# A change to a kernel

A Trainium2 kernel in raw Bass. Each change is traced through the code before it is run; then its result is given, and at the end why.

## The inputs

From the reference program:

~~~python
kernel_name = 'mk_xattn_ffn_d1_seqx_r4_08d96b'
~~~

The reference program's inputs, by name, type and shape:

~~~text
x: float32 [16, 256, 256]
ctx_1024: float32 [16, 256, 256]
L0_xattn_w_q: float32 [256, 256]
L0_xattn_w_k: float32 [256, 256]
L0_xattn_w_v: float32 [256, 256]
L0_xattn_w_o: float32 [256, 256]
L0_ffn_q_node_w: float32 [15, 256]
L0_ffn_q_node_b: float32 [15]
L0_ffn_q_w1: float32 [16, 256, 64]
L0_ffn_q_b1: float32 [16, 64]
L0_ffn_q_w2: float32 [16, 64, 256]
L0_ffn_q_b2: float32 [16, 256]
L0_ffn_k_node_w: float32 [15, 256]
L0_ffn_k_node_b: float32 [15]
L0_ffn_k_w1: float32 [16, 256, 64]
L0_ffn_k_b1: float32 [16, 64]
L0_ffn_k_w2: float32 [16, 64, 256]
L0_ffn_k_b2: float32 [16, 256]
L0_ffn_v_node_w: float32 [15, 256]
L0_ffn_v_node_b: float32 [15]
L0_ffn_v_w1: float32 [16, 256, 64]
L0_ffn_v_b1: float32 [16, 64]
L0_ffn_v_w2: float32 [16, 64, 256]
L0_ffn_v_b2: float32 [16, 256]
~~~

## The kernel

This version passes the check below. Parts that the changes do not touch are left out, as marked.

~~~python
from contextlib import ExitStack
import concourse.bass as bass
import numpy as np
from concourse import mybir
FP, BF, FR, I32 = mybir.dt.float32, mybir.dt.bfloat16, mybir.dt.float32r, mybir.dt.int32
ALU, ACT, AX = mybir.AluOpType, mybir.ActivationFunctionType, mybir.AxisListType
P = 128
NB, S, D = 16, 256, 256
T = S // P
C = D // P
NH = 16
DK = D // NH
HQ = 32 // DK
PARTS = 4
KS = PARTS * DK
KM = KS + 2
TREES, LEAVES, NODES, HID = 3, 16, 15, 64
TL = TREES * LEAVES
RUN = P
NTOK = NB * S
BLOCKS = (NTOK - LEAVES) // RUN + LEAVES
BLOCKS += -BLOCKS % 8
ROWS = BLOCKS * RUN
EPS = 1e-5
NEG = -3.0e38
SC = DK ** -0.5
SC2 = D ** -0.5
PAIRS = NH // 2
STACKS = 5
LAG = 3
U = 4
UP = 4
PAIRB = BLOCKS // 2
W2, B1 = C * HID, C * HID + D
WROW = B1 + 1
HORDER = [8 * c + 2 * g + par for c in range(C) for par in range(HQ) for g in range(4)]
def build(nc, x, ctxT, wqT, wkT, wvT, woT, nodeT, nodeb, leafw, out):
    ctx = ExitStack()
    scope = ExitStack()
    with ctx:
        def sb(name, shape, dt=FP, at=ctx):
            return at.enter_context(nc.sbuf_tensor(name, shape, dt))
        def sem(name):
            return ctx.enter_context(nc.semaphore(name))
        def sems(name, n=2):
            return [sem(f"{name}{i}") for i in range(n)]
        xs_dram = [nc.dram_tensor(f"xs_dram{t}", [ROWS, D], FP, kind="Internal").ap() for t in range(TREES)]
        parts_dram = [nc.dram_tensor(f"parts_dram{i}", [2, C, 2, P, S], FP, kind="Internal").ap() for i in range(2)]
        ys_dram = [nc.dram_tensor(f"ys_dram{t}", [ROWS, D], FP, kind="Internal").ap() for t in range(TREES)]
        x1_dram = nc.dram_tensor("x1_dram", [NTOK, D], FP, kind="Internal").ap()
        ident = sb("ident", [P, P])
        identb = sb("identb", [P, P], BF)
        mask2 = sb("mask2", [P, 2 * P], BF)
        trib = sb("trib", [P, P], BF)
        onesb = sb("onesb", [P, P], BF)
        xn2 = sb("xn2", [P, NB, T * D])
        onehot = sb("onehot", [P, NB, T * TL], BF)
        rank = sb("rank", [P, NB, T * TREES])
        count = sb("count", [P, TL])
        PAD = LEAVES // 2
        run = [sb(f"run{i}", [P, TREES, PAD + LEAVES]) for i in range(5)]
        count_i = [sb(f"count_i{i}", [P, TREES, LEAVES], I32) for i in range(3)]
        place = sb("place", [P, NB * T * TREES], I32)
        blockleaf = sb("blockleaf", [P, TREES * BLOCKS], I32)
        pairs = [ctx.enter_context(nc.psum_tensor(f"banks{i}", [P, 2, 512], FP)) for i in range(4)]
        banks = [pairs[i // 2][:, i % 2, :] for i in range(8)]
        def at(name, shape, dt=FP):
            return sb(name, shape, dt, scope)
        wq, wk, wv, wo = (at(n, [P, C, D]) for n in ("wq", "wk", "wv", "wo"))
        ndT = at("ndT", [P, C, TREES * NODES])
        ndb = at("ndb", [P, T, TREES * NODES])
        zero = at("zero", [P, D])
        xt = [at(f"xt{i}", [P, T, D]) for i in range(2)]
        ct = [at(f"ct{i}", [P, C, S]) for i in range(2)]
        xr = [at(f"xr{i}", [P, T, D]) for i in range(2)]
        xn = [at(f"xn{i}", [P, T, D]) for i in range(2)]
        xnT = at("xnT", [P, C * S])
        q_hi, q_lo, k_hi, k_lo = ([at(f"{n}{i}", [P, C, S], FR) for i in range(2)]
                                  for n in ("q_hi", "q_lo", "k_hi", "k_lo"))
        q4 = [at(f"q4{i}", [KM, NH, S], FR) for i in range(2)]
        k4 = [at(f"k4{i}", [KM, NH, S], FR) for i in range(2)]
        vp = [at(f"vp{i}", [P, T, NH, 32]) for i in range(2)]
        pt = at("pt", [P, NH, 384])
        mneg = [at(f"mneg{i}", [P, T, NH]) for i in range(2)]
        m_hi, m_lo = at("m_hi", [NH, S], FR), at("m_lo", [NH, S], FR)
        nd = [at(f"nd{i}", [P, C * S]) for i in range(HQ)]
        rden = [at(f"rden{i}", [P, T * C * 4]) for i in range(HQ)]
        arow = at("arow", [P, T, D])
        aT = at("aT", [P, C * S])
        x1 = [at(f"x1{i}", [P, T, D]) for i in range(2)]
        xn2s = [at(f"xn2s{i}", [P, T, D]) for i in range(2)]
        xn2T = at("xn2T", [P, C * S])
        st1, st2 = at("st1", [P, T, 6]), at("st2", [P, T, 6])
        mv1, mv2 = at("mv1", [P, T, 2]), at("mv2", [P, T, 2])
        ve1, ve2, rs1, rs2 = (at(n, [P, T]) for n in ("ve1", "ve2", "rs1", "rs2"))
        mhalf = at("mhalf", [P, T])
        sc = at("sc", [P, T, TREES * NODES])
        g2 = at("g2", [P, T * TREES, NODES, 2])
        l2, l3 = at("l2", [P, T * TREES, 4]), at("l3", [P, T * TREES, 8])
        oh = [at(f"oh{i}", [P, T * TREES * LEAVES], BF) for i in range(2)]
        rk = at("rk", [P, T, TL])
        rp = at("rp", [P, T, TL])
        scope.close()
        wb = [sb(f"wb{i}", [P, 2, WROW]) for i in range(UP)]
        xb = [sb(f"xb{i}", [P, 2, D]) for i in range(UP)]
        xbT = [sb(f"xbT{i}", [P, C, 2, P]) for i in range(2)]
        hT = [[sb(f"hT{i}_{e}", [HID + 1, P]) for e in range(2)] for i in range(2)]
        yb = [sb(f"yb{i}", [P, 2, D]) for i in range(UP)]
        iota_i = sb("iota_i", [P, BLOCKS], I32)
        q_all = sb("q_all", [P, NB, T * D])
        ffn = ExitStack()
        wl = sb("wl", [P, TL, WROW], FP, ffn)
        iota_b = sb("iota_b", [P, BLOCKS], FP, ffn)
        offs = sb("offs", [P, TREES, LEAVES], FP, ffn)
        tmp_p = sb("tmp_p", [P, NB * T, TL], FP, ffn)
        placef = sb("placef", [P, NB * T, TREES], FP, ffn)
        cmp_b = sb("cmp_b", [P, TREES, BLOCKS, LEAVES], FP, ffn)
        leaff = sb("leaff", [P, TREES * BLOCKS], FP, ffn)
        ffn.close()
        pidx = [sb(f"pidx{i}", [P, T * TREES], I32) for i in range(U)]
        k_all = xn2
        qr, kr, vr = ([sb(f"{n}{i}", [P, T, D]) for i in range(U)] for n in ("qr", "kr", "vr"))
        qT, kT = ([sb(f"{n}{i}", [P, C * S]) for i in range(2)] for n in ("qT", "kT"))
        pr = [sb(f"pr{i}", [P, T, S]) for i in range(2)]
        prT = [sb(f"prT{i}", [P, T, S]) for i in range(2)]
        m2, mb2, sum2, rsum2 = ([sb(f"{n}{i}", [P, T]) for i in range(2)]
                                for n in ("m2", "mb2", "sum2", "rsum2"))
        x1r = [sb(f"x1r{i}", [P, T, D]) for i in range(U)]
        res = [sb(f"res{i}", [P, T, D]) for i in range(U)]
        consts, weights = sem("consts"), sem("weights")
        wt_late = sems("wt_late", TREES)
        x_in, c_in, xr_in = sems("x_in"), sems("c_in"), sems("xr_in")
        zeroed = sem("zeroed")
        (stats1, aggr1, var1, rstd1, xn_done, xnT_ps, xnT_sb, q_ps, qh_sb, ql_sb, k_ps, kh_sb, kl_sb,
         v_ps, v_sb, s_ps, max_sb, mT_ps, mh_sb, ml_sb, st_ps, exp_sb, sel_sb, pv_ps, nd_sb, ndT_ps, rden_sb, a_sb, aT_ps, aT_sb,
         wo_ps, x1_sb, stats2, aggr2, var2, rstd2, xn2_sb, xn2_kept, xn2T_ps, xn2T_sb, node_ps, sc_sb,
         g_step, lvl2, lvl3, oh_sb, oh_kept, rank_ps, rk_sb, rp_sb, rank_kept, count_up) = (
            sem(n) for n in
            ("stats1 aggr1 var1 rstd1 xn_done xnT_ps xnT_sb q_ps qh_sb ql_sb k_ps kh_sb kl_sb "
             "v_ps v_sb s_ps max_sb mT_ps mh_sb ml_sb st_ps exp_sb sel_sb pv_ps nd_sb ndT_ps rden_sb a_sb aT_ps aT_sb "
             "wo_ps x1_sb stats2 aggr2 var2 rstd2 xn2_sb xn2_kept xn2T_ps xn2T_sb node_ps sc_sb "
             "g_step lvl2 lvl3 oh_sb oh_kept rank_ps rk_sb rp_sb rank_kept count_up").split())
        stacked = [sems(f"stacked_r{r}_") for r in range(4)]
        unloaded = sems("unloaded")
        passed = sem("passed")
        m_row, k_ones = sem("m_row"), sem("k_ones")
        x1_out = sems("x1_out")
        route, iotas, placed, leaves = sem("route"), sem("iotas"), sem("placed"), sem("leaves")
        scat = sems("scat", TREES)
        (xbT_ps, xbT_sb, h_ps, h_sb, y_ps, y_sb, w_cp, hT_one) = (
            sem(n) for n in "xbT_ps xbT_sb h_ps h_sb y_ps y_sb w_cp hT_one".split())
        xb_in, y_out = sems("xb_in", UP), sems("y_out", UP)
        q_in, k_in = sem("q_in"), sem("k_in")
        qk_in, v_in = sems("qk_in", U), sems("v_in", U)
        (idx_cp, tq_ps, qT_sb, tk_ps, kT_sb, s2_ps, m2_sb, mb2_sb, e2_sb, rs2_sb, pT_ps, pT_sb, o_ps,
         res_sb) = (sem(n) for n in ("idx_cp tq_ps qT_sb tk_ps kT_sb s2_ps m2_sb mb2_sb e2_sb rs2_sb "
                                     "pT_ps pT_sb o_ps res_sb").split())
        x1r_in, r_out = sems("x1r_in", U), sems("r_out", U)
        def ge(eng, semaphore, value):
            if not isinstance(value, int) or value > 0:
                eng.wait_ge(semaphore, value)
        def apart(eng):
            eng.sem_inc(passed)
        def pipeline(step, eng):
            for b in range(-3, 6):
                step(b, b // 2, b % 2)
            with eng.Fori(3, NB // 2 - 2) as i:
                for u in range(2):
                    step(i * 2 + u, i, u)
            for b in range(NB - 4, NB + 3):
                step(b, b // 2, b % 2)
        def has(b, k):
            return not isinstance(b, int) or 0 <= b + k < NB
        def upto(b, k):
            return min(b + k + 1, NB) if isinstance(b, int) else b + (k + 1)
        def ge_edge(eng, semaphore, b, k):
            if isinstance(b, int):
                ge(eng, semaphore, upto(b, k))
        NCONST = 17
# ... lines 180 to 182 left out
        def _(sp):
            def load_x(b, s):
                ge(sp, xn_done, T * (b - 1))
                sp.dma_start(xt[s][:], x[bass.ds(b * S, S), :].rearrange("(t p) d -> p t d", p=P)).then_inc(x_in[s], 16)
            def load_c(b, s):
                ge(sp, v_ps, b - 1)
                sp.dma_start(ct[s][:], ctxT[bass.ds(b * D, D), :].rearrange("(c p) k -> p c k", p=P)).then_inc(c_in[s], 16)
            def load_xr(b, s):
                ge(sp, x1_sb, b - 1)
                sp.dma_start(xr[s][:], x[bass.ds(b * S, S), :].rearrange("(t p) d -> p t d", p=P)).then_inc(xr_in[s], 16)
            def unload(b, n, s, m):
                hi, lo, hi_sem, lo_sem = ((q_hi, q_lo, qh_sb, ql_sb), (k_hi, k_lo, kh_sb, kl_sb))[m]
                if m == 0:
                    for r in range(4):
                        ge(sp, stacked[r][s], 16 * STACKS * n)
                sp.wait_ge(hi_sem, b + 1)
                sp.wait_ge(lo_sem, b + 1)
                for r, part in enumerate((hi, lo)):
                    sp.dma_start(parts_dram[s][m, :, r].rearrange("c p k -> p c k"), part[s][:].bitcast(FP)).then_inc(unloaded[s], 16)
            def stack(b, s, r, ms=(0, 1)):
                ge(sp, st_ps, PAIRS * (b - 2) + 2 * r + 2)
                c, par = r // HQ, r % HQ
                hs = slice(4 * r, 4 * r + 4)
                def rows(m, r0, r1):
                    return parts_dram[s][m, c, r0:r1].rearrange("r (d h e) k -> (r d) h e k", h=4, e=HQ)[:, :, par, :]
                for m, full, at_row, src in ((0, q4, 0, rows(0, 0, 2)), (0, q4, 2, rows(0, 1, 2)), (0, q4, 3, rows(0, 0, 1)),
                                             (1, k4, 0, rows(1, 0, 2)), (1, k4, 2, rows(1, 0, 2))):
                    if m in ms:
                        sp.dma_start(full[s][DK * at_row:DK * at_row + src.shape[0], hs, :].bitcast(FP), src).then_inc(stacked[r][s], 16)
            def step(b, n, u):
                early = isinstance(b, int) and b == -3
                if has(b, 3) and not early:
                    load_x(b + 3, 1 - u)
                if has(b, 1):
                    stack(b + 1, 1 - u, 2)
                if has(b, 1):
                    stack(b + 1, 1 - u, 3)
                if has(b, 2):
                    unload(b + 2, n + 1, u, 0)
                if has(b, 1):
                    k = ROWS // NB
                    for tree in range(TREES):
                        sp.dma_start(xs_dram[tree][bass.ds((b + 1) * k, k), :].rearrange("(p r) d -> p r d", p=P),
                                     zero[:].unsqueeze(1).to_broadcast([P, k // P, D])).then_inc(zeroed, 16)
                if has(b, -1):
                    load_xr(b - 1, 1 - u)
                if has(b, -2):
                    ge(sp, x1_sb, b - 1)
                    sp.dma_start(x1_dram[bass.ds((b - 2) * S, S), :].rearrange("(t p) d -> p t d", p=P),
                                 x1[u][:]).then_inc(x1_out[u], 16)
                if has(b, 2):
                    sp.wait_ge(unloaded[u], 64 * (n + 1) + 32)
                    unload(b + 2, n + 1, u, 1)
                    stack(b + 2, u, 0, ms=(0,))
                    sp.wait_ge(unloaded[u], 64 * (n + 2))
                    stack(b + 2, u, 0, ms=(1,))
                if has(b, 3) and not early:
                    load_c(b + 3, 1 - u)
                if has(b, 2):
                    stack(b + 2, u, 1)
            load_x(0, 0)
            load_c(0, 0)
            sp.wait_ge(consts, NCONST)
            pipeline(step, sp)
            sp.wait_ge(count_up, NB)
            sp.wait_ge(xn2_kept, NB)
            for s in range(2):
                sp.wait_ge(x1_out[s], 16 * (NB // 2))
            sp.wait_ge(zeroed, 16 * NB * TREES)
            for t in range(TREES):
                sp.dma_start(wl[:, t * LEAVES:(t + 1) * LEAVES, :], leafw[t]).then_inc(wt_late[t], 16)
            def pair_rows(ap, g):
                return ap[bass.ds(g * 2 * RUN, 2 * RUN), :].rearrange("(o p) d -> p o d", p=P)
            def load_pair(tree, i, w):
                g = i * UP + w
                ge(sp, xbT_ps, g + 1 - UP)
                sp.dma_start(xb[w][:], pair_rows(xs_dram[tree], g - tree * PAIRB)).then_inc(xb_in[w], 16)
            def store_pair(tree, i, w):
                g = i * UP + w
                sp.wait_ge(y_sb, g + 1)
                sp.dma_start(pair_rows(ys_dram[tree], g - tree * PAIRB), yb[w][:]).then_inc(y_out[w], 16)
            K = PAIRB // UP
            for tree in range(TREES):
                sp.wait_ge(scat[tree], 16 * NB * T)
                for w in range(UP):
                    load_pair(tree, tree * K, w)
                    if tree > 0:
                        store_pair(tree - 1, tree * K - 1, w)
                with sp.Fori(tree * K + 1, (tree + 1) * K) as i:
                    for w in range(UP):
                        load_pair(tree, i, w)
                        store_pair(tree, i - 1, w)
            for w in range(UP):
                store_pair(TREES - 1, TREES * K - 1, w)
            def rows(ap, b):
                return ap[bass.ds(b * S, S), :].rearrange("(t p) d -> p t d", p=P)
            def load_qk(i, u):
                b = i * U + u
                ge(sp, tq_ps, b - U + 1)
                ge(sp, tk_ps, b - U + 1)
                for dst, src in ((qr, q_all), (kr, k_all)):
                    sp.dma_start(dst[u][:].rearrange("p t d -> p (t d)"),
                                 src[:, bass.ds(b, 1), :].rearrange("p o n -> p (o n)")).then_inc(qk_in[u], 16)
            def load_x1r(i, u):
                b = i * U + u
                ge(sp, res_sb, T * (b - U + 1))
                sp.dma_start(x1r[u][:], rows(x1_dram, b)).then_inc(x1r_in[u], 16)
            def store_final(i, u):
                b = i * U + u
                sp.wait_ge(res_sb, T * (b + 1))
                sp.dma_start(rows(out, b), res[u][:]).then_inc(r_out[u], 16)
            sp.wait_ge(y_sb, TREES * PAIRB)
            sp.wait_ge(q_in, 16 * NB * T)
            sp.wait_ge(k_in, 16 * NB * T)
            for u in range(U):
                load_qk(0, u)
                load_x1r(0, u)
            with sp.Fori(1, NB // U) as i:
# ... lines 301 to 310 left out
        def _(pe):
            mm = nc.tensor.matmul
            def project(ps, w, actT):
                for o in range(C):
                    for c in range(C):
                        last = mm(ps[:, o * S:o * S + S], w[:, c, o * P:o * P + P], actT(c),
                                  start=(c == 0), stop=(c == C - 1))
                return last
            def scores(b, n, u, j):
                if j % 2 == 0:
                    pe.wait_ge(stacked[j // 2][1 - u], 16 * STACKS * (n + 1 + u))
                ge(pe, max_sb, PAIRS * (b + 1) + j)
                for e in range(2):
                    t, ps, q, k = 2 * j + e, S_BANKS[:, e, :], q4[1 - u], k4[1 - u]
                    mm(ps[:, 0:S], q[0:KS, t, P:S], k[0:KS, t, :], start=True, stop=False)
                    mm(ps[:, S:S + P], q[0:KS, t, 0:P], k[0:KS, t, 0:P], start=False, stop=False)
                for e in range(2):
                    last = mm(S_BANKS[:, e, P:S + P], identb[:], mask2[:], start=False, stop=True)
                last.then_inc(s_ps, 1)
            def scores_T(b, u, p):
                if p == 0:
                    pe.wait_ge(m_row, 32 * (b + 1))
                    if isinstance(b, int) and b in (0, 1):
                        pe.wait_ge(k_ones, b + 1)
                ge(pe, exp_sb, PAIRS * b + p)
                for e in range(2):
                    t, ps, q, k = 2 * p + e, ST_BANKS[:, e, :], q4[u], k4[u]
                    mm(ps[:, 0:S], k[0:KM, t, 0:P], q[0:KM, t, :], start=True, stop=True)
                    last = mm(ps[:, S:S + P], k[0:KM, t, P:S], q[0:KM, t, P:S], start=True, stop=True)
                last.then_inc(st_ps, 1)
# ... lines 341 to 355 left out
            def rows_of(b, par):
                pe.wait_ge(nd_sb, HQ * (b - 1) + par + 1)
                for t in range(T):
                    for c in range(C):
                        last = nc.tensor.transpose(W_BANKS[par][:, (t * C + c) * P:(t * C + c) * P + P],
                                                   nd[par][:, c * S + t * P:c * S + t * P + P], ident[:])
                last.then_inc(ndT_ps, 1)
# ... lines 363 to 462 left out
            G = TREES * PAIRB
            def block_T(i, u):
                g = i * UP + u
                pe.wait_ge(xb_in[u], 16 * (i + 1))
                ge(pe, xbT_sb, g - 1)
                for c in range(C):
                    for e in range(2):
                        at0 = (c * 2 + e) * P
                        last = nc.tensor.transpose(banks[u % 2][:, at0:at0 + P], xb[u][:, e, c * P:c * P + P], ident[:])
                last.then_inc(xbT_ps, 1)
            def block_h(i, u):
                g = i * UP + u
                pe.wait_ge(xbT_sb, g + 1)
                pe.wait_ge(w_cp, 2 * (g + 1))
                ge(pe, h_sb, 2 * (g - 1))
                for c in range(C):
                    for e in range(2):
                        last = mm(banks[2 + u % 2][e * HID:(e + 1) * HID, 0:P], wb[u][:, e, c * HID:c * HID + HID],
                                  xbT[u % 2][:, c, e, :], start=(c == 0), stop=(c == C - 1))
                last.then_inc(h_ps, 1)
            def block_out(i, u):
                g = i * UP + u
                pe.wait_ge(h_sb, 2 * (g + 1))
                ge(pe, y_sb, g - 1)
                for e in range(2):
                    last = mm(banks[4 + u % 2][:, e * D:e * D + D], hT[u % 2][e][:], wb[u][0:HID + 1, e, W2:W2 + D],
                              start=True, stop=True)
                last.then_inc(y_ps, 1)
            def blocks(i, more):
                for u in range(UP):
                    if u + 2 < UP or more:
                        block_T(i + (u + 2) // UP, (u + 2) % UP)
                    if u + 1 < UP or more:
                        block_h(i + (u + 1) // UP, (u + 1) % UP)
                    block_out(i, u)
# ... lines 498 to 506 left out
            def transposes(i, u):
                b = i * U + u
                pe.wait_ge(qk_in[u], 32 * (i + 1))
                for ps, src, done, free in ((banks[0], qr[u], tq_ps, qT_sb), (banks[1], kr[u], tk_ps, kT_sb)):
                    ge(pe, free, b)
                    for t in range(T):
                        for c in range(C):
                            last = nc.tensor.transpose(ps[:, c * S + t * P:c * S + t * P + P],
                                                       src[:, t, c * P:c * P + P], ident[:])
                    last.then_inc(done, 1)
            def scores(i, u):
                b, w = i * U + u, u % 2
                pe.wait_ge(qT_sb, b + 1)
                pe.wait_ge(kT_sb, b + 1)
                ge(pe, e2_sb, T * (b - 1))
                for t in range(T):
                    for c in range(C):
                        last = mm(banks[2 + w][:, t * S:t * S + S], qT[w][:, c * S + t * P:c * S + t * P + P],
                                  kT[w][:, c * S:c * S + S], start=(c == 0), stop=(c == C - 1))
                last.then_inc(s2_ps, 1)
            def probs_T(i, u):
                b, w = i * U + u, u % 2
                pe.wait_ge(e2_sb, T * (b + 1))
                ge(pe, pT_sb, b - 1)
                for qt in range(T):
                    for kt in range(T):
                        last = nc.tensor.transpose(banks[4 + w][:, kt * S + qt * P:kt * S + qt * P + P],
                                                   pr[w][:, qt, kt * P:kt * P + P], ident[:])
                last.then_inc(pT_ps, 1)
            def values(i, u):
                b, w = i * U + u, u % 2
                pe.wait_ge(pT_sb, b + 1)
                pe.wait_ge(v_in[u], 32 * (i + 1))
                ge(pe, res_sb, T * (b - 1))
                for t in range(T):
                    for kt in range(T):
                        last = mm(banks[6 + w][:, t * D:t * D + D], prT[w][:, kt, t * P:t * P + P], vr[u][:, kt, :],
                                  start=(kt == 0), stop=(kt == T - 1))
                last.then_inc(o_ps, 1)
            def finals(i, more):
                for u in range(U):
                    if u + 2 < U or more:
                        transposes(i + (u + 2) // U, (u + 2) % U)
                    probs_T(i, u)
                    if u + 1 < U or more:
                        scores(i + (u + 1) // U, (u + 1) % U)
                    values(i, u)
# ... lines 554 to 561 left out
        def _(act):
            def exps(b, p):
                act.wait_ge(st_ps, PAIRS * b + p + 1)
                if p % 2 == 0:
                    ge(act, pv_ps, 4 * (b - 1) + p // 2 + 1)
                nc.scalar.activation(pt[:, 2 * p:2 * p + 2, :], ST_BANKS[:, :, 0:S + P], ACT.Exp,
                                     scale=SC).then_inc(exp_sb, 1)
            def weighed(b, par):
                act.wait_ge(pv_ps, 4 * (b - 1) + 3 + par)
                ge(act, ndT_ps, HQ * (b - 2) + par + 1)
                nc.scalar.copy(nd[par][:], W_BANKS[par][:]).then_inc(nd_sb, 1)
            def step(b, n, u):
                for j in range(PAIRS):
# ... lines 575 to 588 left out
                    if j == 4 and has(b, 2):
                        act.wait_ge(k_ps, b + 3)
                        nc.scalar.copy(k_hi[u][:].rearrange("p c k -> p (c k)"), G7[:]).then_inc(kh_sb, 1)
                    if j == 4 and has(b, -2):
                        act.wait_ge(xn2_sb, T * (b - 1))
                        nc.scalar.copy(xn2[:, bass.ds(b - 2, 1), :],
                                       xn2s[u][:].rearrange("p t d -> p (t d)")).then_inc(xn2_kept, 1)
                    if j == 5 and has(b, -1):
                        weighed(b, 1)
                    if j == 5 and has(b, -2):
                        act.wait_ge(xn2T_ps, b - 1)
                        ge(act, node_ps, b - 2)
                        nc.scalar.copy(xn2T[:], G6[:]).then_inc(xn2T_sb, 1)
                    if j == 6 and has(b, 1):
                        act.wait_ge(v_ps, b + 2)
                        ge(act, pv_ps, 4 * b)
                        nc.scalar.copy(vp[1 - u][:].rearrange("p t h c -> p (t h) c")[:, :, 0:DK],
                                       G7[:].rearrange("p (m c) -> p m c", c=DK)).then_inc(v_sb, 1)
                    if j >= LAG and has(b, 0):
                        exps(b, j - LAG)
                    if j < LAG and has(b, -1):
                        exps(b - 1, j + PAIRS - LAG)
                    if j == 1 and has(b, 0):
                        act.wait_ge(mh_sb, b + 1)
                        act.wait_ge(ml_sb, b + 1)
                        ge(act, st_ps, PAIRS * (b - 1))
                        act.dma_start(q4[u][KS:KS + 1, :, :].bitcast(FP), m_hi[:].bitcast(FP)).then_inc(m_row, 16)
                        act.dma_start(q4[u][KS + 1:KS + 2, :, :].bitcast(FP), m_lo[:].bitcast(FP)).then_inc(m_row, 16)
            for dst, src in ((wq, wqT), (wk, wkT), (wv, wvT), (wo, woT)):
                act.dma_start(dst[:], src.rearrange("(c p) n -> p c n", p=P)).then_inc(weights, 16)
            act.dma_start(ndT[:], nodeT.rearrange("(c p) n -> p c n", p=P)).then_inc(weights, 16)
            for t in range(T):
                act.dma_start(ndb[:, t, :], nodeb.to_broadcast([P, TREES * NODES])).then_inc(weights, 16)
            pipeline(step, act)
            act.wait_ge(hT_one, 4)
            def copy_xT(i, u):
                g = i * UP + u
                act.wait_ge(xbT_ps, g + 1)
                ge(act, h_ps, g - 1)
                nc.scalar.copy(xbT[u % 2][:].rearrange("p c e k -> p (c e k)"), banks[u % 2][:]).then_inc(xbT_sb, 1)
            def relu(i, u):
                g = i * UP + u
                act.wait_ge(h_ps, g + 1)
                ge(act, y_ps, g - 1)
                for e in range(2):
                    hs = slice(e * HID, (e + 1) * HID)
                    nc.scalar.activation(hT[u % 2][e][0:HID, :], banks[2 + u % 2][hs, 0:P], ACT.Relu,
                                         bias=wb[u][hs, e, B1:B1 + 1]).then_inc(h_sb, 1)
            def copy_y(i, u):
                act.wait_ge(y_ps, i * UP + u + 1)
                ge(act, y_out[u], 16 * i)
                nc.scalar.copy(yb[u][:].rearrange("p e d -> p (e d)"), banks[4 + u % 2][:]).then_inc(y_sb, 1)
            def blocks(i, after):
                for u in range(UP):
                    if u + 2 < UP or after:
                        copy_xT(i + (u + 2) // UP, (u + 2) % UP)
                    if u + 1 < UP or after:
                        relu(i + (u + 1) // UP, (u + 1) % UP)
                    copy_y(i, u)
            copy_xT(0, 0)
            copy_xT(0, 1)
            relu(0, 0)
            blocks(0, True)
            with act.Fori(1, TREES * PAIRB // UP - 1) as i:
                blocks(i, True)
            blocks(TREES * PAIRB // UP - 1, False)
            def copy_qT(i, u):
                b = i * U + u
                act.wait_ge(tq_ps, b + 1)
                ge(act, s2_ps, b - 1)
                nc.scalar.copy(qT[u % 2][:], banks[0][:]).then_inc(qT_sb, 1)
            def exps(i, u):
                b, w = i * U + u, u % 2
                act.wait_ge(mb2_sb, b + 1)
                ge(act, pT_ps, b - 1)
                ge(act, rs2_sb, b - 1)
                for t in range(T):
                    nc.scalar.activation(pr[w][:, t, :], banks[2 + w][:, t * S:t * S + S], ACT.Exp, scale=SC2,
                                         bias=mb2[w][:, t:t + 1], accum_out=sum2[w][:, t:t + 1]).then_inc(e2_sb, 1)
            def finals(i, more):
                for u in range(U):
                    if u + 2 < U or more:
                        copy_qT(i + (u + 2) // U, (u + 2) % U)
                    if u + 1 < U or more:
                        exps(i + (u + 1) // U, (u + 1) % U)
            copy_qT(0, 0)
            exps(0, 0)
            copy_qT(0, 1)
            finals(0, True)
            with act.Fori(1, NB // U - 1) as i:
                finals(i, True)
            finals(NB // U - 1, False)
        @block.vector
        def _(v):
            def norm_in(b, n, s):
                v.wait_ge(x_in[s], 16 * (n + 1))
                for t in range(T):
                    nc.vector.bn_stats(st1[:, t, :], xt[s][:, t, :]).then_inc(stats1, 1)
                v.wait_ge(stats1, T * (b + 1))
                ge(v, rstd1, b)
                apart(v)
                for t in range(T):
                    nc.vector.bn_aggr(mv1[:, t, :], st1[:, t, :]).then_inc(aggr1, 1)
            def norm_out(b, s):
                v.wait_ge(rstd1, b + 1)
                ge(v, xnT_ps, b - 1)
                for t in range(T):
                    nc.vector.tensor_scalar(xn[s][:, t, :], xt[s][:, t, :], mv1[:, t, 0:1], rs1[:, t:t + 1],
                                            ALU.subtract, ALU.mult).then_inc(xn_done, 1)
            def divide(b, par):
                v.wait_ge(ndT_ps, HQ * (b - 1) + par + 1)
                heads = W_BANKS[par][:].rearrange("p (m c) -> p m c", c=32)
                nc.vector.reciprocal(rden[par][:], heads[:, :, DK]).then_inc(rden_sb, 1)
                v.wait_ge(rden_sb, HQ * (b - 1) + par + 1)
                ge(v, aT_ps, b - 1)
                nc.vector.tensor_tensor(arow[:].rearrange("p t (m e c) -> p (t m) e c", e=HQ, c=DK)[:, :, par, :],
                                        heads[:, :, 0:DK],
                                        rden[par][:].unsqueeze(2).to_broadcast([P, T * C * 4, DK]),
                                        ALU.mult).then_inc(a_sb, 1)
            def low_part(b, u, hi, lo, hi_sem, lo_sem):
                v.wait_ge(hi_sem, b + 3)
                nc.vector.tensor_tensor(lo[u][:].rearrange("p c k -> p (c k)"), G7[:],
                                        hi[u][:].bitcast(FP).rearrange("p c k -> p (c k)"),
                                        ALU.subtract).then_inc(lo_sem, 1)
            def residual(b, n, u):
                v.wait_ge(wo_ps, b - 1)
                v.wait_ge(xr_in[u], 16 * n)
                ge(v, x1_out[u], 16 * (n - 1))
                ge(v, xn2_sb, T * (b - 2))
                nc.vector.tensor_tensor(x1[u][:].rearrange("p t d -> p (t d)"), G7[:],
                                        xr[u][:].rearrange("p t d -> p (t d)"), ALU.add).then_inc(x1_sb, 1)
            def residual_stats(b, u):
                v.wait_ge(x1_sb, b - 1)
                for t in range(T):
                    nc.vector.bn_stats(st2[:, t, :], x1[u][:, t, :]).then_inc(stats2, 1)
                v.wait_ge(stats2, T * (b - 1))
                ge(v, rstd2, b - 2)
                apart(v)
                for t in range(T):
                    nc.vector.bn_aggr(mv2[:, t, :], st2[:, t, :]).then_inc(aggr2, 1)
            def step(b, n, u):
                for j in range(PAIRS):
# ... lines 731 to 736 left out
                    if has(b, 1):
                        v.wait_ge(s_ps, PAIRS * (b + 1) + j + 1)
                        if j == 0:
                            ge(v, mT_ps, b)
                        for t, cols in ((1, slice(0, S)), (0, slice(S, S + P))):
                            last = nc.vector.tensor_reduce(mneg[1 - u][:, t, 2 * j:2 * j + 2], S_BANKS[:, :, cols],
                                                           axis=AX.X, op=ALU.max, negate=True)
# ... lines 744 to 754 left out
                    if j == 2 and has(b, -2):
                        v.wait_ge(rstd2, b - 1)
                        ge(v, xn2T_ps, b - 3)
                        ge(v, xn2_kept, b - 3)
                        for t in range(T):
                            nc.vector.tensor_scalar(xn2s[u][:, t, :], x1[u][:, t, :], mv2[:, t, 0:1],
# ... lines 761 to 773 left out
            def tree(b, n, u):
# ... lines 775 to 782 left out
                R = T * TREES
                src = g2[:, :, 0, :]
                for lvl, (dst, done) in enumerate(((l2[:], lvl2), (l3[:], lvl3),
                                                   (oh[u][:].rearrange("p (r l) -> p r l", l=LEAVES), oh_sb))):
                    m = 2 << lvl
                    if done is oh_sb:
# ... lines 789 to 797 left out
            def ranks(b, n, u):
# ... lines 799 to 807 left out
                v.wait_ge(rp_sb, b - 2)
                nc.vector.tensor_reduce(rank[:, bass.ds(b - 3, 1), :], rp[:].rearrange("p t (r l) -> p (t r) l", l=LEAVES),
                                        axis=AX.X, op=ALU.add).then_inc(rank_kept, 1)
                nc.vector.tensor_copy(onehot[:, bass.ds(b - 3, 1), :], oh[1 - u][:]).then_inc(oh_kept, 1)
# ... lines 812 to 815 left out
            def done(ins):
                steps[0] += 1
                ins.then_inc(route, 1)
                v.wait_ge(route, steps[0])
            v.wait_ge(count_up, NB)
            v.wait_ge(rank_kept, NB)
            v.wait_ge(oh_kept, NB)
            shift = RUN.bit_length() - 1
            done(nc.vector.tensor_scalar(count_i[0][:].rearrange("p r l -> p (r l)"), count[:], float(RUN - 1), None, ALU.add))
            done(nc.vector.tensor_scalar(count_i[1][:], count_i[0][:], shift, None, ALU.logical_shift_right))
            done(nc.vector.tensor_scalar(count_i[2][:], count_i[1][:], shift, None, ALU.logical_shift_left))
            done(nc.vector.tensor_copy(run[0][:, :, PAD:], count_i[2][:]))
            for k in range(4):
                w, a, o = 1 << k, run[k], run[k + 1]
                done(nc.vector.tensor_tensor(o[:, :, PAD:], a[:, :, PAD:], a[:, :, PAD - w:PAD - w + LEAVES], ALU.add))
            done(nc.vector.tensor_tensor(offs[:], run[4][:, :, PAD:], run[0][:, :, PAD:], ALU.subtract))
            for r in range(TREES):
                ls = slice(r * LEAVES, (r + 1) * LEAVES)
                done(nc.vector.tensor_tensor(tmp_p[:, :, ls], onehot[:].rearrange("p b (t m) -> p (b t) m", t=T)[:, :, ls],
                                             offs[:, r, :].unsqueeze(1).to_broadcast([P, NB * T, LEAVES]), ALU.mult))
                done(nc.vector.tensor_reduce(placef[:, :, r], tmp_p[:, :, ls], axis=AX.X, op=ALU.add))
                nc.vector.tensor_tensor(place[:].rearrange("p (t r) -> p t r", r=TREES)[:, :, r], placef[:, :, r],
                                        rank[:].rearrange("p b (t r) -> p (b t) r", r=TREES)[:, :, r],
                                        ALU.add).then_inc(placed, 1)
            v.wait_ge(iotas, 1)
            done(nc.vector.tensor_copy(iota_b[:], iota_i[:]))
            for r in range(TREES):
                last = nc.vector.tensor_tensor(cmp_b[:, r], iota_b[:].unsqueeze(2).to_broadcast([P, BLOCKS, LEAVES]),
                                               run[4][:, r, PAD:].unsqueeze(1).to_broadcast([P, BLOCKS, LEAVES]), ALU.is_ge)
                done(last)
            done(nc.vector.tensor_reduce(leaff[:], cmp_b[:].rearrange("p r b l -> p (r b) l"), axis=AX.X, op=ALU.add))
            for r in range(TREES):
                bs = slice(r * BLOCKS, (r + 1) * BLOCKS)
                last = nc.vector.tensor_scalar(blockleaf[:, bs], leaff[:, bs], float(LEAVES - 1), float(r * LEAVES),
                                               ALU.min, ALU.add)
            last.then_inc(leaves, 1)
            for u in range(2):
                for e in range(2):
                    nc.vector.memset(hT[u][e][HID:HID + 1, :], 1.0).then_inc(hT_one, 1)
            v.wait_ge(leaves, 1)
            def take_weights(i, u):
                g = i * UP + u
                for e in range(2):
                    leaf = v.value_load(blockleaf[0:1, bass.ds(2 * g + e, 1)], min_val=0, max_val=TL - 1)
                    if e == 0:
                        ge(v, y_ps, g - UP + 1)
                    nc.vector.tensor_copy(wb[u][:, e, :], wl[:, bass.ds(leaf, 1), :].rearrange("p o n -> p (o n)")
                                          ).then_inc(w_cp, 1)
            K = PAIRB // UP
            for tree in range(TREES):
                v.wait_ge(wt_late[tree], 16)
                for u in range(UP):
                    take_weights(tree * K, u)
                with v.Fori(tree * K + 1, (tree + 1) * K) as i:
                    for u in range(UP):
                        take_weights(i, u)
            def copy_kT(i, u):
                b = i * U + u
                v.wait_ge(tk_ps, b + 1)
                ge(v, s2_ps, b - 1)
                nc.vector.tensor_copy(kT[u % 2][:], banks[1][:]).then_inc(kT_sb, 1)
            def maxima(i, u):
                b, w = i * U + u, u % 2
                v.wait_ge(s2_ps, b + 1)
                nc.vector.tensor_reduce(m2[w][:], banks[2 + w][:].rearrange("p (t k) -> p t k", t=T), axis=AX.X,
                                        op=ALU.max, negate=True).then_inc(m2_sb, 1)
                v.wait_ge(m2_sb, b + 1)
                ge(v, e2_sb, T * (b - 1))
                nc.vector.tensor_scalar(mb2[w][:], m2[w][:], SC2, None, ALU.mult).then_inc(mb2_sb, 1)
            def copy_pT(i, u):
                b, w = i * U + u, u % 2
                v.wait_ge(pT_ps, b + 1)
                ge(v, o_ps, b - 1)
                nc.vector.tensor_copy(prT[w][:].rearrange("p t k -> p (t k)"), banks[4 + w][:]).then_inc(pT_sb, 1)
                nc.vector.reciprocal(rsum2[w][:], sum2[w][:]).then_inc(rs2_sb, 1)
            def finish(i, u):
                b, w = i * U + u, u % 2
                v.wait_ge(rs2_sb, b + 1)
                v.wait_ge(o_ps, b + 1)
                v.wait_ge(x1r_in[u], 16 * (i + 1))
                ge(v, r_out[u], 16 * i)
                for t in range(T):
                    nc.vector.scalar_tensor_tensor(res[u][:, t, :], banks[6 + w][:, t * D:t * D + D],
                                                   rsum2[w][:, t:t + 1], x1r[u][:, t, :],
                                                   ALU.mult, ALU.add).then_inc(res_sb, 1)
            def finals(i, more):
                for u in range(U):
                    if u + 2 < U or more:
                        copy_kT(i + (u + 2) // U, (u + 2) % U)
                    copy_pT(i, u)
                    if u + 1 < U or more:
                        maxima(i + (u + 1) // U, (u + 1) % U)
                    finish(i, u)
            copy_kT(0, 0)
            maxima(0, 0)
            copy_kT(0, 1)
            finals(0, True)
            with v.Fori(1, NB // U - 1) as i:
# ... lines 914 to 916 left out
        def _(gp):
            pool = nc.gpsimd
            for tile, value in ((ident, 0.0), (mask2, 0.0), (trib, 1.0), (onesb, 1.0), (mhalf, -0.5), (zero, 0.0),
                                (count, 0.0), (vp[0], 1.0), (vp[1], 1.0), (run[0], 0.0), (run[1], 0.0),
                                (run[2], 0.0), (run[3], 0.0)):
                pool.memset(tile[:], value).then_inc(consts, 1)
            gp.wait_ge(consts, 13)
            pool.affine_select(out=ident[:], in_=ident[:], compare_op=ALU.not_equal, fill=1.0, base=0,
                               pattern=[[-1, P]], channel_multiplier=1).then_inc(consts, 1)
            m2v = mask2[:].rearrange("p (e k) -> p e k", e=2)
            pool.affine_select(out=m2v, in_=m2v, compare_op=ALU.is_ge, fill=NEG, base=0,
                               pattern=[[0, 2], [-1, P]], channel_multiplier=1).then_inc(consts, 1)
            pool.affine_select(out=trib[:], in_=trib[:], compare_op=ALU.is_gt, fill=0.0, base=0,
                               pattern=[[1, P]], channel_multiplier=-1).then_inc(consts, 1)
            gp.wait_ge(consts, 16)
            pool.tensor_copy(identb[:], ident[:]).then_inc(consts, 1)
            gp.wait_ge(consts, NCONST)
            def rsqrt(b, aggr, mv, ve, var_sem, rs, rstd_sem, prev_read):
                gp.wait_ge(aggr, T * (b + 1))
                ge(gp, *prev_read)
                apart(gp)
                pool.tensor_scalar(ve[:], mv[:, :, 1], EPS, None, ALU.add).then_inc(var_sem, 1)
                gp.wait_ge(var_sem, b + 1)
                pool.tensor_tensor(rs[:], ve[:], mhalf[:], ALU.pow).then_inc(rstd_sem, 1)
            def select(b, p):
                gp.wait_ge(exp_sb, PAIRS * b + p + 1)
                apart(gp)
                for cols in (slice(0, P), slice(S, S + P)):
                    dg = pt[:, 2 * p:2 * p + 2, cols]
                    last = pool.affine_select(out=dg, in_=dg, compare_op=ALU.is_ge, fill=0.0, base=0,
                                              pattern=[[0, 2], [1, P]], channel_multiplier=-1)
                last.then_inc(sel_sb, 1)
            def step(b, n, u):
                for j in range(PAIRS):
                    if j == 1 and has(b, -2):
                        rsqrt(b - 2, aggr2, mv2, ve2, var2, rs2, rstd2, (xn2_sb, T * (b - 2)))
                    if j == 4 and has(b, 3):
                        rsqrt(b + 3, aggr1, mv1, ve1, var1, rs1, rstd1, (xn_done, T * (b + 3)))
                    if j >= LAG and has(b, 0):
                        select(b, j - LAG)
                    if j < LAG and has(b, -1):
                        select(b - 1, j + PAIRS - LAG)
            pipeline(step, gp)
            gp.wait_ge(count_up, NB)
            for s in range(2):
                gp.wait_ge(x1_out[s], 16 * (NB // 2))
            pool.iota(iota_i[:], pattern=[[RUN, BLOCKS]], base=0, channel_multiplier=0).then_inc(iotas, 1)
            gp.wait_ge(zeroed, 16 * NB * TREES)
            gp.wait_ge(xn2_kept, NB)
            def scatter(tree):
                gp.wait_ge(placed, tree + 1)
                for t in range(NB * T):
                    k = t * TREES + tree
                    gp.indirect_dma_start(xs_dram[tree], bass.IndirectOffsetOnAxis(ap=place[:, k:k + 1], axis=0),
                                          xn2[:, t // T, (t % T) * D:(t % T) * D + D], None).then_inc(scat[tree], 16)
            for tree in range(TREES):
                scatter(tree)
            for tree, (rows_all, done) in enumerate(((q_all, q_in), (k_all, k_in))):
                for s in range(UP):
                    gp.wait_ge(y_out[s], 16 * (tree + 1) * PAIRB // UP)
                if rows_all is xn2:
                    for s in range(TREES):
                        gp.wait_ge(scat[s], 16 * NB * T)
                for t in range(NB * T):
                    m = t * TREES + tree
                    gp.wait_ge(y_ps, (tree + 1) * PAIRB + t * (PAIRB - 2) // (NB * T))
                    gp.indirect_dma_start(rows_all[:, t // T, (t % T) * D:(t % T) * D + D], None, ys_dram[tree],
                                          bass.IndirectOffsetOnAxis(ap=place[:, m:m + 1], axis=0)).then_inc(done, 16)
            for s in range(UP):
                gp.wait_ge(y_out[s], 16 * TREES * PAIRB // UP)
            def gather(i, u):
                b = i * U + u
                ge(gp, o_ps, b - U + 1)
                ge(gp, v_in[u], 32 * i)
                pool.tensor_copy(pidx[u][:], place[:, bass.ds(b * T * TREES, T * TREES)]).then_inc(idx_cp, 1)
                gp.wait_ge(idx_cp, b + 1)
                apart(gp)
                for t in range(T):
                    m = t * TREES + TREES - 1
                    gp.indirect_dma_start(vr[u][:, t, :], None, ys_dram[TREES - 1],
                                          bass.IndirectOffsetOnAxis(ap=pidx[u][:, m:m + 1], axis=0)
                                          ).then_inc(v_in[u], 16)
            for u in range(U):
                gather(0, u)
            with gp.Fori(1, NB // U) as i:
                for u in range(U):
                    gather(i, u)
def kernel(**a):
    import concourse.bacc as bacc
    from concourse.bass_utils import run_bass_kernel_spmd as run
    a = {k: np.asarray(v) for k, v in a.items()}
    n = {k: a[f"L0_xattn_{k}"] for k in ("w_q", "w_k", "w_v", "w_o")}
    f = {k: np.stack([a[f"L0_ffn_{t}_{k}"] for t in "qkv"]) for k in ("node_w", "node_b", "w1", "b1", "w2", "b2")}
    leafw = np.zeros((TREES, P, LEAVES, WROW), np.float32)
    leafw[:, :, :, 0:W2] = f["w1"].reshape(TREES, LEAVES, C, P, HID).transpose(0, 3, 1, 2, 4).reshape(TREES, P, LEAVES, W2)
    leafw[:, 0:HID, :, W2:B1] = f["w2"].transpose(0, 2, 1, 3)
    leafw[:, HID, :, W2:B1] = f["b2"]
    leafw[:, :, :, B1] = np.tile(f["b1"].transpose(0, 2, 1), (1, 2, 1))
    def by_dim(w):
        return w.reshape(D, C, NH // C, DK).transpose(0, 1, 3, 2).reshape(D, D)
    arrays = {
        "x": a["x"].reshape(NTOK, D),
        "ctxT": a["ctx_1024"].transpose(0, 2, 1).reshape(NB * D, S),
        "wqT": by_dim(n["w_q"].T), "wkT": by_dim(n["w_k"].T), "wvT": n["w_v"].T, "woT": n["w_o"].T,
        "nodeT": f["node_w"].reshape(TREES * NODES, D).T,
        "nodeb": f["node_b"].reshape(1, TREES * NODES),
        "leafw": leafw,
    }
    arrays = {k: np.ascontiguousarray(v) for k, v in arrays.items()}
    nc = bacc.Bacc("TRN2", target_bir_lowering=False, num_devices=1)
    args = {k: nc.dram_tensor(k, v.shape, mybir.dt.from_np(v.dtype), kind="ExternalInput").ap()
            for k, v in arrays.items()}
    out = nc.dram_tensor("out", (NTOK, D), FP, kind="ExternalOutput").ap()
    build(nc, **args, out=out)
    r = run(nc, [arrays], core_ids=[0])
    return r.results[0]["out"].reshape(NB, S, D)
~~~

## The check

Each version is built for the chip and then run in the instruction-level simulator with its race detector on. The run must end, and the outputs must be finite and agree with the reference within bounds. A version can fail by a data race, a semaphore race, a deadlock, NaN or inf, wrong values, a read of memory that it has not written, or a refusal by the build. The simulator fills memory that was never written with NaN and refuses most reads of bytes that still belong to an earlier tile. The race detector takes semaphore waits and drains, with what follows from them, as order. Queue order serves between TensorE's matmuls and transposes, except in the row-tile case below; on another engine it does not order a compute instruction's write after an earlier compute instruction's read, whatever the distance. It also counts as data races, when nothing orders them, two engines on one PSUM bank and 32-partition quadrant, reads included; two matmuls from different row tiles of one tiling mode into one bank and quadrant; and two Pool instructions in which different Q7 cores both read or both write the same 16 partitions, the cores being counted from each operand's start partition. A wait on an engine's compute instruction covers its earlier compute instructions. Most reads of SBUF or PSUM bytes last written under another tensor's name are refused, padding included.

## Change 1, to the kernel above

~~~diff
--- before.py
+++ after.py
@@ -34,7 +34,7 @@
 W2, B1 = C * HID, C * HID + D
 WROW = B1 + 1
 HORDER = [8 * c + 2 * g + par for c in range(C) for par in range(HQ) for g in range(4)]
-def build(nc, x, ctxT, wqT, wkT, wvT, woT, nodeT, nodeb, leafw, out):
+def build(nc, x, ctxT, wqT, wkT, wvT, woT, nodeT, nodeb, leafw1, leafw2, out):
     ctx = ExitStack()
     scope = ExitStack()
     with ctx:
@@ -128,7 +128,7 @@
         x1r = [sb(f"x1r{i}", [P, T, D]) for i in range(U)]
         res = [sb(f"res{i}", [P, T, D]) for i in range(U)]
         consts, weights = sem("consts"), sem("weights")
-        wt_late = sems("wt_late", TREES)
+        wt_late, w_pad = sems("wt_late", TREES), sem("w_pad")
         x_in, c_in, xr_in = sems("x_in"), sems("c_in"), sems("xr_in")
         zeroed = sem("zeroed")
         (stats1, aggr1, var1, rstd1, xn_done, xnT_ps, xnT_sb, q_ps, qh_sb, ql_sb, k_ps, kh_sb, kl_sb,
@@ -250,7 +250,10 @@
                 sp.wait_ge(x1_out[s], 16 * (NB // 2))
             sp.wait_ge(zeroed, 16 * NB * TREES)
             for t in range(TREES):
-                sp.dma_start(wl[:, t * LEAVES:(t + 1) * LEAVES, :], leafw[t]).then_inc(wt_late[t], 16)
+                ts = slice(t * LEAVES, (t + 1) * LEAVES)
+                sp.dma_start(wl[:, ts, 0:W2], leafw1[t]).then_inc(wt_late[t], 16)
+                sp.wait_ge(w_pad, t + 1)
+                sp.dma_start(wl[0:HID + 1, ts, W2:WROW], leafw2[t]).then_inc(wt_late[t], 16)
             def pair_rows(ap, g):
                 return ap[bass.ds(g * 2 * RUN, 2 * RUN), :].rearrange("(o p) d -> p o d", p=P)
             def load_pair(tree, i, w):
@@ -633,7 +636,7 @@
                 for e in range(2):
                     hs = slice(e * HID, (e + 1) * HID)
                     nc.scalar.activation(hT[u % 2][e][0:HID, :], banks[2 + u % 2][hs, 0:P], ACT.Relu,
-                                         bias=wb[u][hs, e, B1:B1 + 1]).then_inc(h_sb, 1)
+                                         bias=wb[u][0:HID, e, B1:B1 + 1]).then_inc(h_sb, 1)
             def copy_y(i, u):
                 act.wait_ge(y_ps, i * UP + u + 1)
                 ge(act, y_out[u], 16 * i)
@@ -863,7 +866,7 @@
                                           ).then_inc(w_cp, 1)
             K = PAIRB // UP
             for tree in range(TREES):
-                v.wait_ge(wt_late[tree], 16)
+                v.wait_ge(wt_late[tree], 32)
                 for u in range(UP):
                     take_weights(tree * K, u)
                 with v.Fori(tree * K + 1, (tree + 1) * K) as i:
@@ -961,8 +964,11 @@
             for s in range(2):
                 gp.wait_ge(x1_out[s], 16 * (NB // 2))
             pool.iota(iota_i[:], pattern=[[RUN, BLOCKS]], base=0, channel_multiplier=0).then_inc(iotas, 1)
+            gp.wait_ge(xn2_kept, NB)
+            gp.wait_ge(iotas, 1)
+            for t in range(TREES):
+                pool.memset(wl[HID:P, t * LEAVES:(t + 1) * LEAVES, W2:WROW], 0.0).then_inc(w_pad, 1)
             gp.wait_ge(zeroed, 16 * NB * TREES)
-            gp.wait_ge(xn2_kept, NB)
             def scatter(tree):
                 gp.wait_ge(placed, tree + 1)
                 for t in range(NB * T):
@@ -1007,11 +1013,11 @@
     a = {k: np.asarray(v) for k, v in a.items()}
     n = {k: a[f"L0_xattn_{k}"] for k in ("w_q", "w_k", "w_v", "w_o")}
     f = {k: np.stack([a[f"L0_ffn_{t}_{k}"] for t in "qkv"]) for k in ("node_w", "node_b", "w1", "b1", "w2", "b2")}
-    leafw = np.zeros((TREES, P, LEAVES, WROW), np.float32)
-    leafw[:, :, :, 0:W2] = f["w1"].reshape(TREES, LEAVES, C, P, HID).transpose(0, 3, 1, 2, 4).reshape(TREES, P, LEAVES, W2)
-    leafw[:, 0:HID, :, W2:B1] = f["w2"].transpose(0, 2, 1, 3)
-    leafw[:, HID, :, W2:B1] = f["b2"]
-    leafw[:, :, :, B1] = np.tile(f["b1"].transpose(0, 2, 1), (1, 2, 1))
+    leafw1 = f["w1"].reshape(TREES, LEAVES, C, P, HID).transpose(0, 3, 1, 2, 4).reshape(TREES, P, LEAVES, C * HID)
+    leafw2 = np.zeros((TREES, HID + 1, LEAVES, D + 1), np.float32)
+    leafw2[:, 0:HID, :, 0:D] = f["w2"].transpose(0, 2, 1, 3)
+    leafw2[:, HID, :, 0:D] = f["b2"]
+    leafw2[:, 0:HID, :, D] = f["b1"].transpose(0, 2, 1)
     def by_dim(w):
         return w.reshape(D, C, NH // C, DK).transpose(0, 1, 3, 2).reshape(D, D)
     arrays = {
@@ -1020,7 +1026,7 @@
         "wqT": by_dim(n["w_q"].T), "wkT": by_dim(n["w_k"].T), "wvT": n["w_v"].T, "woT": n["w_o"].T,
         "nodeT": f["node_w"].reshape(TREES * NODES, D).T,
         "nodeb": f["node_b"].reshape(1, TREES * NODES),
-        "leafw": leafw,
+        "leafw1": leafw1, "leafw2": leafw2,
     }
     arrays = {k: np.ascontiguousarray(v) for k, v in arrays.items()}
     nc = bacc.Bacc("TRN2", target_bir_lowering=False, num_devices=1)
~~~

### Trace

1. The hunks in order:
 - `build` takes `leafw1, leafw2` instead of `leafw`.
 - A new semaphore `w_pad` is added.
 - SP loads `wl` by two DMAs per tree, with a `w_pad` wait between them.
 - The relu bias moves from partitions `hs` to `0:HID`.
 - Vector waits for 32 on `wt_late[tree]`.
 - Pool waits `xn2_kept` earlier, waits `iotas`, and memsets `wl[64:128, ..., 128:385]` three times before its `zeroed` wait.
 - The host builds `leafw1`, `leafw2` and passes both.

2. Shapes. W2 = 2*64 = 128, B1 = 384, WROW = 385.
 - `leafw1[t]` is [128, 16, 128], against `wl[:, ts, 0:W2]` = [128, 16, 128].
 - `leafw2[t]` is [65, 16, 257], against `wl[0:65, ts, 128:385]` = [65, 16, 257].
 - In `leafw2`, columns 0..255 hold w2 (rows 0..63) and b2 (row 64). Column 256 holds b1, landing at `wl` column 384 = B1.
 - The transposes are the old ones without the tile, and names agree in `arrays`, `args` and `build`. `leafw1` keeps the input's dtype, as `x` does.
 - With 65 partitions the DMA splits over 13 engines, 5 rows of 16 runs each, far below the descriptor limit the Trainium skill gives. Legal.

3. Is every byte of `wl` written before Vector copies it? `take_weights` copies all 128 partitions and 385 columns of a leaf.
 - Columns 0..127 come from DMA 1.
 - Columns 128..384 on partitions 0..64 come from DMA 2.
 - The same columns on 65..127 come from the memset.
 All three write under the name `wl`. The cover is complete.

4. The overlap. Memset and DMA 2 both write partition 64. `sp.wait_ge(w_pad, t + 1)` stands before DMA 2 of tree t. Memset t raises `w_pad` to t+1: 1, 2, 3, from one engine only, so only the intended memset, with its predecessors, meets each value. DMA 1 needs no such wait, since its columns end at 127 and the memset starts at 128.

5. Does Vector see all three writers? `v.wait_ge(wt_late[tree], 32)` needs the full 16 of both DMAs, because 32 is their total and nothing else increments that semaphore. The Trainium skill's DMA page warns that two DMAs sharing a semaphore make an intermediate value ambiguous; here only the final total is awaited. DMA 2 was issued after the `w_pad` wait, so the memset is covered too. Tree 1's writes may run during tree 0's copies, but they go to leaves 16..31, while tree 0's blocks read 0..15 by `min(leaf, 15) + 0`.

6. What did `wl`'s bytes hold before? Counting from the scope's start:
 - New tiles: wb 12320, xb 8192, xbT 4096, hT 2048, yb 8192, iota_i 192 (BLOCKS = 48), q_all 32768. So `wl` starts near 67808 and, with 73920 bytes, ends near 141728.
 - Old tiles: wq..wo to 8192, ndT and ndb to 8912, zero to 9936, xt, ct, xr, xn to 26320, xnT to 28368, hi/lo parts to 44752, q4 to 77520, k4 to 110288, vp to 118480, pt to 143056.
 `wl` therefore lies on q4[1], k4, vp and pt. Small padding does not change that.

7. Is the memset safe ahead of `gp.wait_ge(zeroed, ...)`? Those DMAs read `zero` at 8912..9936, under `wb`, not `wl`. Its other old neighbours are q4, k4, vp and pt. The last accesses there are:
 - the stacking and `m_row` DMAs, which PE awaits through `stacked` and `m_row`;
 - PE's score reads, which precede the exps and maxima;
 - ScalarE's writes of `vp` and `pt`, Pool's selects, and PE's value matmuls, which feed `pv_ps` and then `nd_sb`, `ndT_ps`, `a_sb`, the residual and the norm.
 `xn2_kept >= NB` closes the chain for the last batch: it waits `xn2_sb`, which waits `rstd2`, `x1_sb`, `wo_ps`. Some matmul lines are left out, but Pool also waits `count_up` = NB and `x1_out`, and SP's passing load over these bytes used the same set plus `zeroed`, whose read is elsewhere.

8. Pool cores. The iota starts at partition 0, so core 4 writes 64..79; the memset starts at 64, so core 0 writes 64..79. Different cores writing the same partitions would race. `gp.wait_ge(iotas, 1)` before the first memset closes it. The three memsets share start partition 64, hence the same cores, on different leaves. Selects and rsqrt writes before them reach Pool's waits through `sel_sb` and `rstd2` consumers.

9. Pool instructions after the memsets. The scatters are indirect DMAs reading `place` and `xn2`. The next ordinary Pool write is `pool.tensor_copy(pidx[u]...)` from partition 0, again different cores on 64..127. Before it Pool waits `y_out`, whose DMAs SP issued after `w_pad >= 3`. The memsets are thereby ordered before it.

10. Deadlock? SP waits for `w_pad` 1..3. Pool reaches the memsets after `count_up`, `x1_out`, `iotas` and `xn2_kept`. SP issued the `x1` stores earlier, and the rest come from Vector, PE, ScalarE or Pool itself. SP's later loads need `scat`, which follows the memsets. No cycle.

11. The bias. For e = 1 the input is `banks[2 + u % 2][64:128, 0:P]`, the output `hT[...][0:64]`, the bias now `wb[u][0:64, e, 384]`. Does ScalarE accept a bias starting at another partition than its input? The SBUF page of the Trainium skill describes an operand as its own start address, with one channel count per instruction; all three have 64 channels. Input and output already start apart in this very instruction. The quadrant warnings concern VectorE and SBUF pairs, and this input lies in PSUM. Lane i takes b1[i] from partition i, which `leafw2` row i supplies. In the old layout partition 64+i held the same number. Column B1 on row 64 is zero and unread by relu. The values agree.

12. Timing of that bias read: `wb[u]` is rewritten only after `y_ps >= g - UP + 1`, and y follows `h_sb` of the same block, so the read precedes the rewrite. PE waits `w_cp` 2(g+1) before the h matmuls and ScalarE waits `h_ps`, so both slots are written first. `block_out` reads `wb` rows 0..64, b2 included.

13. Weighing. No fault stands. The riskiest new access is the memset of `wl[64:128]`, closed on one side by the Pool waits on `count_up`, `xn2_kept` and `iotas`, and on the other by `sp.wait_ge(w_pad, t + 1)`. The residual doubt is a builder check on the bias's start partition, which the Trainium skill does not state. The forecast is a pass.

Verdict before the run: it passes the check (chance of passing: 88 in 100).

### Result

The version passed the check. It also gave the right result on a Trainium2 chip.

## Why change 1 passed

A near version read memory that it had not written, or went out of bounds:

~~~text
RuntimeError: Attempt to read data for sbuf tensor wl (id: 108) accessed memory that's potentially conflicting with
  - q41 (line 42, 
~~~

From that version to this one:

~~~diff
--- before.py
+++ after.py
@@ -129,5 +129,5 @@
         res = [sb(f"res{i}", [P, T, D]) for i in range(U)]
         consts, weights = sem("consts"), sem("weights")
-        wt_late = sems("wt_late", TREES)
+        wt_late, w_pad = sems("wt_late", TREES), sem("w_pad")
         x_in, c_in, xr_in = sems("x_in"), sems("c_in"), sems("xr_in")
         zeroed = sem("zeroed")
@@ -253,4 +253,5 @@
                 ts = slice(t * LEAVES, (t + 1) * LEAVES)
                 sp.dma_start(wl[:, ts, 0:W2], leafw1[t]).then_inc(wt_late[t], 16)
+                sp.wait_ge(w_pad, t + 1)
                 sp.dma_start(wl[0:HID + 1, ts, W2:WROW], leafw2[t]).then_inc(wt_late[t], 16)
             def pair_rows(ap, g):
@@ -964,6 +965,9 @@
                 gp.wait_ge(x1_out[s], 16 * (NB // 2))
             pool.iota(iota_i[:], pattern=[[RUN, BLOCKS]], base=0, channel_multiplier=0).then_inc(iotas, 1)
+            gp.wait_ge(xn2_kept, NB)
+            gp.wait_ge(iotas, 1)
+            for t in range(TREES):
+                pool.memset(wl[HID:P, t * LEAVES:(t + 1) * LEAVES, W2:WROW], 0.0).then_inc(w_pad, 1)
             gp.wait_ge(zeroed, 16 * NB * TREES)
-            gp.wait_ge(xn2_kept, NB)
             def scatter(tree):
                 gp.wait_ge(placed, tree + 1)
~~~

The risk was the unchanged copy `nc.vector.tensor_copy(wb[u][:, e, :], wl[:, bass.ds(leaf, 1), :]...)`, which reads all 128 partitions and 385 columns of a leaf. The old DMA filled them all. The second new DMA fills columns 128..384 only on partitions 0..64. `pool.memset(wl[HID:P, ...], 0.0)` supplies the remaining rows.

The near version had neither that memset nor the `w_pad` wait. Its message blames a read of `wl` that conflicts with `q41`. By byte count, `wl` starts at 67808 and `q4[1]` occupies 61136..77520, measured from the scope's start. Leaf 0's tail starts at 68320, inside it. The truncated message prints no partitions, but rows 65..127 are the only part of a leaf that the near version leaves unwritten. Of these, `q4[1]`, with KM = 66 rows, holds row 65, which the `m_lo` DMA wrote. The deciding rule is the check's: most reads of SBUF or PSUM bytes last written under another tensor's name are refused, and this copy's read is among them.

The memset overlaps the DMA on partition 64, which holds b2. `sp.wait_ge(w_pad, t + 1)` makes the DMA land last, and Vector's wait for 32 covers both DMAs and, through them, the memset. `gp.wait_ge(iotas, 1)` separates the memset, whose cores count from partition 64, from earlier Pool writes that start at partition 0.

No printed use reads the padded rows after the copy. The near version on a chip: not run.

The trace in hindsight. Step 3 decided it: the two DMAs and the memset cover every byte the copy reads, under `wl`'s own name. Steps 4 and 5 close the overlap on partition 64 and the count of 32; steps 8 and 9 close the Pool cores. Step 6 recounts correctly (67808, 141728, 143056), and its placement on `q4[1]` fits the `q41` in the near version's message.

Step 7 rests partly on left-out matmul and `xn2_sb` lines, and leans on SP's older load having used the same waits; the pass settles that ordering for the checker. Step 11's doubt, a bias starting at partition 0 beside an input at 64, is settled by the build and by the right result on the chip.

To carry over. When a load is narrowed to fewer partitions, compare it with every unchanged full-width copy of the tile, and find who writes the remaining rows under that name. If a memset that supplies them overlaps the load, check the order between the two writers.
